# A change to a kernel

A Trainium2 kernel in raw Bass. Each change is traced through the code before it is run; then its result is given, and at the end why.

## The inputs

From the reference program:

~~~python
kernel_name = 'mk_prb_d1_jaxref_r8_73d949'
_drawn_inputs = setup_inputs
def setup_inputs(seed: int=0):
    np.random.seed(seed)
    _w = jnp.asarray
    def _L0_attn_setup():
        import jax, jax.numpy as jnp
        import numpy as np
        from math import sqrt
        ROPE_BASE = 6000.0
        def _rope_tables(seq_len, rope_dim, dtype):
            inv_freq = 1.0 / ROPE_BASE ** (jnp.arange(0, rope_dim, 2, dtype=jnp.float32) / rope_dim)
            t = jnp.arange(seq_len, dtype=jnp.float32)
            freqs = jnp.outer(t, inv_freq)
            emb = jnp.concatenate([freqs, freqs], axis=-1)
            return (jnp.cos(emb).astype(dtype), jnp.sin(emb).astype(dtype))
        def _rotate_half(x):
            x1, x2 = jnp.split(x, 2, axis=-1)
            return jnp.concatenate([-x2, x1], axis=-1)
        key = jax.random.key(seed)
        k1, k2, k3 = jax.random.split(key, 3)
        B, S, D = (2, 256, 128)
        H, DK = (16, 64)
        x = jax.random.normal(k1, (B, S, D), dtype=jnp.float32)
        W_qkv = jax.random.normal(k2, (3, H, DK, D), dtype=jnp.float32) * 0.02
        W_o = jax.random.normal(k3, (D, H * DK), dtype=jnp.float32) * 0.02
        return {'x': x, 'W_qkv': W_qkv, 'W_o': W_o}
    _L0_attn_in = _L0_attn_setup()
    def _L0_ffn_setup():
        import jax, jax.numpy as jnp
        import numpy as np
        TOP_K = 2
        key = jax.random.key(seed)
        ks = jax.random.split(key, 5)
        B, T, D, F, E = (2, 256, 128, 512, 8)
        x = jax.random.normal(ks[0], (B, T, D), dtype=jnp.float32)
        router_w = jax.random.normal(ks[1], (D, E + 1), dtype=jnp.float32) * 0.02
        router_b = jax.random.normal(ks[2], (E + 1,), dtype=jnp.float32) * 0.02
        w1 = jax.random.normal(ks[3], (E, D, F), dtype=jnp.float32) * 0.02
        w2 = jax.random.normal(ks[4], (E, F, D), dtype=jnp.float32) * 0.02
        return {'x': x, 'router_w': router_w, 'router_b': router_b, 'w1': w1, 'w2': w2}
    _L0_ffn_in = _L0_ffn_setup()
    _d = {'L0_attn_x': _L0_attn_in['x'], 'L0_attn_W_qkv': _L0_attn_in['W_qkv'], 'L0_attn_W_o': _L0_attn_in['W_o'], 'L0_ffn_router_w': _L0_ffn_in['router_w'], 'L0_ffn_router_b': _L0_ffn_in['router_b'], 'L0_ffn_w1': _L0_ffn_in['w1'], 'L0_ffn_w2': _L0_ffn_in['w2']}
    _x0 = _d['L0_attn_x']
    _d['L0_attn_x'] = jax.random.normal(jax.random.fold_in(jax.random.key(seed), 1), (32, 256, 128), dtype=_x0.dtype)
    del _x0
    return _d
def setup_inputs(seed=0):
    import zlib
    import numpy as np
    out = dict(_drawn_inputs(seed))
    spreads = {}
    factors = {'L0_ffn_router_b': 4.64,
     'L0_ffn_w1': 5.693,
     'L0_ffn_w2': 5.602,
     'L0_attn_W_qkv': 2.808,
     'L0_attn_W_o': 2.831}
    for name, (base, spread) in spreads.items():
        noise = np.random.default_rng([zlib.crc32(name.encode()), seed]).standard_normal(out[name].shape)
        drawn = base * np.exp(spread * noise) if base else spread * noise
        out[name] = jnp.asarray(drawn.astype(out[name].dtype))
    for name, factor in factors.items():
        out[name] = (out[name] * factor).astype(out[name].dtype)
    return out
~~~

## The kernel

This version passes the check below. Parts that the changes do not touch are left out, as marked.

~~~python
from contextlib import ExitStack
import concourse.bass as bass
from concourse import mybir
F32 = mybir.dt.float32
F16 = mybir.dt.float16
I16 = mybir.dt.int16
I32 = mybir.dt.int32
ALU = mybir.AluOpType
ACT = mybir.ActivationFunctionType
AX = mybir.AxisListType
P = 128
B, SEQ, D = 32, 256, 128
H, DK = 16, 64
ROPE = DK // 2
E, F = 8, 512
NT = B * SEQ // P
TPS = SEQ // P
# ... lines 18 to 20 left out
TOP = 2
MID = B // 2
PER = NT // MID
EARLY = 4
ET = 2 * P
MAX_T = NT * P // ET
TILES = TOP * NT * P // ET + E
SPARE = P
ROWS = SPARE + TILES * ET
BODY = 4
# ... lines 31 to 35 left out
W_SCALE = 64.0
UNSCALE = 1.0 / W_SCALE
EPS = 1e-5
MASKED = 3.0e38
PW = P + 2 * P
PROLOGUE = [("rest", 0), ("rest", 1), ("rope", 0), ("rope", 1), ("rest", 2), ("rest", 3), ("rope", 2), ("rope", 3),
            ("v_low", 0), ("v_low", 1)]
BESIDE = [
    [("rest", 0)], [("rope", 0)], [("rest", 1)], [("rope", 1)],
    [("rest", 2)], [("rope", 2)], [("rest", 3)], [("rope", 3)],
# ... lines 46 to 60 stand in the diff
    out = []
    for s, units in enumerate(BESIDE):
        for kind, j in units:
            if (at in FILLS and kind == "y") or (at == FINAL and kind in NEXT):
# ... lines 65 to 72 left out
def attention_and_experts(nc, x, wqk, wvo, rw, rb, experts, tables, sorted_x, sorted_y, out):
    with ExitStack() as ctx:
        def sb(name, shape, dt):
            return ctx.enter_context(nc.sbuf_tensor(name, shape, dt))
        def sem(name):
            return ctx.enter_context(nc.semaphore(name))
# ... lines 79 to 89 left out
        rw_lo = sb("rw_lo", [P, E + 1], F16)
        rb_all = sb("rb_all", [P, E + 1], F32)
        gates = sb("gates", [P, NT, TOP], F32)
        slots = sb("slots", [P, NT, TOP], I32)
        body_experts = sb("body_experts", [1, TILES // BODY], I16)
        stage = sb("stage", [P, BACKS, D], F32)
        rows_at = sb("rows_at", [P, PER * TOP], I32)
        lane_i = sb("lane_i", [P, 1], I32)
        grid_i = sb("grid_i", [P, TILES], I32)
        ident = sb("ident", [P, P], F32)
        rank = sb("rank", [P, E + 1], F32)
        neg_mean = sb("neg_mean", [P, NT], F32)
        rstd = sb("rstd", [P, NT], F32)
        small = sb("small", [P, 4, NT], F32)
        half = sb("half", [P, NT], F32)
        arena = sb("arena", [P, 26 * 1024], F32)
        def view(at, words, dt=F32):
            v = arena[:, at:at + words]
            return v if dt == F32 else v.bitcast(dt)
        STACK0, V, ROT, W, STACK1, PART, OT0, OT1, TURNED, ROPED, MASKS = (
            n * 1024 for n in (0, 4, 6, 7, 11, 15, 19, 21, 23, 24, 25))
        raw_qk = view(OT0, 16 * P).rearrange("p (g n) -> p g n", n=P)
        raw_vo = view(OT1, 2 * H * DK)
        xn = [view(PART + i * 2048, 2048).rearrange("p (t d) -> p t d", d=D) for i in range(2)]
        prob, logit, pick0, pick1 = (view(STACK1 + i * 576, 576).rearrange("p (t e) -> p t e", e=E + 1) for i in range(4))
        below, ones = view(STACK1 + 2304, P), view(STACK1 + 2304 + P, P)
        zero_rows = view(STACK1 + 2304 + 2 * P, D)
        scan = [view(STACK1 + 2688 + i * 512, 512) for i in range(2)]
        by_slot = view(STACK1 + 576, 512).rearrange("p (t e) -> p t e", e=E)
        fills = view(STACK1, E * MAX_T).rearrange("p (s k) -> p s k", k=MAX_T)
        names, at = {}, STACK1 + 3712
        for name, words in (("held", E), ("behind_all", 2 * E), ("tiles", E), ("base", E), ("first_tile", E + 1),
                            ("lane", 1), ("grid", TILES), ("bounds", MAX_T), ("owner", TILES), ("packed", TILES // BODY)):
            names[name] = view(at, words)
            at += words
        assert at <= PART
        held, behind_all, tiles, base, first_tile = (names[n] for n in ("held", "behind_all", "tiles", "base", "first_tile"))
        lane, grid, bounds, owner_f, packed = (names[n] for n in ("lane", "grid", "bounds", "owner", "packed"))
        k_stack, q_stack = ([view(of + at, 2048, F16).rearrange("p (r l u n) -> p r l u n", r=GRP, l=2, u=2)
                             for of in (STACK0, STACK1)] for at in (0, 2048))
        v_sb = view(V, 2048).rearrange("p (t n) -> p t n", t=TPS)
        q_part, k_part = (view(at, 2048, F16).rearrange("p (c l u n) -> p c l u n", c=4, l=2, u=2) for at in (PART, PART + 2048))
        ot_hi = [view(at, 1024, F16).rearrange("p (j t) -> p j t", j=8) for at in (OT0, OT1)]
        ot_lo = [view(at + 1024, 1024, F16).rearrange("p (j t) -> p j t", j=8) for at in (OT0, OT1)]
        by_cos, by_sin = (view(TURNED + i * 512, 512).rearrange("p (c t) -> p c t", c=2) for i in range(2))
        roped = [view(ROPED + i * 512, 512).rearrange("p (c t) -> p c t", c=2) for i in range(2)]
        probs = sb("probs", [P, 4, PW], F32)
# ... lines 137 to 144 stand in the diff
        w_all = view(W, E * 2 * F, F16).rearrange("p (e l k f) -> p e l k f", e=E, l=2, k=2)
        w_hi, w_lo = w_all[:, :, 0, :, :], w_all[:, :, 1, :, :]
        hid = [view(OT1 + i * 512, 512) for i in range(4)]
        hid_hi = [view(TURNED + i * 512, 512, F16).rearrange("p (f t) -> p f t", f=FB) for i in range(2)]
        hid_lo = [view(ROPED + i * 512, 512, F16).rearrange("p (f t) -> p f t", f=FB) for i in range(2)]
        xs = [view(OT0 + i * 256, 256).rearrange("p (k d) -> p k d", d=D) for i in range(BODY)]
        xs_hi = [view(OT0 + 1024 + i * 128, 128, F16) for i in range(2)]
        xs_lo = [view(OT0 + 1280 + i * 128, 128, F16) for i in range(2)]
        ys = [stage[:, 2 * i:2 * i + 2, :] for i in range(2)]
# ... lines 154 to 159 stand in the diff
        wqk_in, wvo_in, const_in = sem("wqk_in"), sem("wvo_in"), sem("const_in")
        raw_in = [sem(f"raw_in{e}") for e in range(E)]
        raw_hi, split = sem("raw_hi"), sem("split")
        zeroed, made = sem("zeroed"), sem("made")
        dv = sem("dv")
        mean_done, squared, var_done, rstd_done, xn_done = (sem(n) for n in ("mean_done", "squared", "var_done", "rstd_done", "xn_done"))
        xT_ready, xT_hi, xT_done, logits_ready, exp_logits = (sem(n) for n in ("xT_ready", "xT_hi", "xT_done", "logits_ready", "exp_logits"))
        logits_done, mixed = sem("logits_done"), sem("mixed")
        cleared, held_ready, behind_ready, routed = (sem(n) for n in ("cleared", "held_ready", "behind_ready", "routed"))
        send_ready, sent = sem("send_ready"), sem("sent")
        pj_ready = sem("pj_ready")
        rest_hi, rest_lo = sem("rest_hi"), sem("rest_lo")
        turn_done, rope_sum, rope_hi = (sem(n) for n in ("turn_done", "rope_sum", "rope_hi"))
        q_rope_lo, k_rope_lo = sem("q_rope_lo"), sem("k_rope_lo")
# ... lines 174 to 183 stand in the diff
        xs_ready, xs_high, xs_done = (sem(n) for n in ("xs_ready", "xs_high", "xs_done"))
        h_ready, h_gelu, h_hi, h_hi_act, h_lo, y2_ready, y2_done = (sem(n) for n in (
            "h_ready", "h_gelu", "h_hi", "h_hi_act", "h_lo", "y2_ready", "y2_done"))
        ys_out = [sem(f"ys_out{i}") for i in range(2)]
        rows_ready = sem("rows_ready")
# ... lines 189 to 195 stand in the diff
        def head_rows(unit, c):
            g = 8 * (unit // 2) + 4 * (c // 2) + 2 * (unit % 2)
            dims = slice(c % 2 * 16, c % 2 * 16 + 16)
# ... lines 199 to 219 left out
        def parts(kind, j):
            of, first_c = q_part if j < 2 else k_part, 0 if kind == "rope" else 2
# ... lines 222 to 224 left out
        def owner(kind, b):
# ... lines 226 to 240 left out
        def _(sp):
# ... lines 242 to 308 left out
            def body(n, last):
                for k in range(BODY):
# ... lines 311 to 316 left out
                    rows = sorted_y[at:at + ET, :] if isinstance(i, int) else sorted_y[bass.ds(at, ET), :]
                    sp.dma_start(rows.rearrange("(k p) d -> p k d", p=P), ys[k % 2]).then_inc(ys_out[k % 2], 16)
# ... lines 319 to 323 left out
            sp.wait_ge(stored, 16 * 2 * (B - MID))
        @block.gpsimd
        def _(pool):
            pool.dma_start(rw_f[:], rw).then_inc(const_in, 16)
            pool.dma_start(rb_all[:], rb.rearrange("(a e) -> a e", a=1).broadcast_to([P, E + 1])).then_inc(const_in, 16)
            half_rope = ROPE // 2
            for rot, n in ((rot_q, 0), (rot_k, 1)):
                for f, row in ((0, 0), (1, half_rope)):
                    pool.dma_start(rot[:, f, :], tables[n, row:row + half_rope, f * SEQ:(f + 1) * SEQ].unsqueeze(0)
                                   .broadcast_to([P // half_rope, half_rope, SEQ])).then_inc(const_in, 16)
            nc.gpsimd.memset(ident[:], 0.0).then_inc(zeroed, 1)
            nc.gpsimd.memset(causal[:], 0.0).then_inc(zeroed, 1)
            nc.gpsimd.memset(half[:], -0.5).then_inc(zeroed, 1)
# ... lines 337 to 342 left out
            nc.gpsimd.affine_select(out=ident[:], in_=ident[:], compare_op=ALU.not_equal, fill=1.0, base=0,
                                    pattern=[[-1, P]], channel_multiplier=1).then_inc(made, 1)
            for at in (0, 2 * P):
                nc.gpsimd.affine_select(out=causal[:, at:at + P], in_=causal[:, at:at + P], compare_op=ALU.is_ge,
                                        fill=MASKED, base=0, pattern=[[-1, P]], channel_multiplier=1).then_inc(made, 1)
            nc.gpsimd.affine_select(out=below, in_=below, compare_op=ALU.is_gt, fill=0.0, base=0,
# ... lines 349 to 354 stand in the diff
                nc.gpsimd.tensor_tensor(rstd[:, ts], small[:, 0, ts], half[:, ts], ALU.pow).then_inc(rstd_done, 1)
            def rope_add(j, m):
                if j >= 2:
# ... lines 358 to 363 left out
                nc.gpsimd.tensor_tensor(r[:, 1, :], by_cos[:, 1, :], by_sin[:, 0, :], ALU.add).then_inc(rope_sum, 1)
            for j in range(ROPES):
                rope_add(j, 0)
            for e in range(EARLY):
                pool.wait_ge(raw_hi, 4 + e)
                nc.gpsimd.tensor_scalar(raw_e[e], raw_e[e], W_SCALE, 1.0, ALU.mult, ALU.mult).then_inc(early_scaled, 1)
            for e in range(EARLY):
# ... lines 371 to 381 stand in the diff
                    in_=stage[:, i // TOP, :], in_offset=None).then_inc(sent, 16)
            def gather(k):
                nc.gpsimd.indirect_dma_start(
                    out=stage[:, k % BACKS, :], out_offset=None, in_=sorted_y[0:ROWS, :],
                    in_offset=bass.IndirectOffsetOnAxis(ap=rows_at[:, k:k + 1], axis=0)).then_inc(gathered[k % BACKS], 16)
            def sample(b, parity, at):
# ... lines 388 to 405 stand in the diff
                    if sends:
                        send(SEND_AT.index(s))
# ... lines 408 to 415 stand in the diff
                pool.wait_ge(done, 16 * TILES // 2)
            latter_samples(pool, sample)
            rest_of(B - 1)
        @block.scalar
        def _(act):
            def raw(dst, src):
                nc.scalar.activation(dst, src, ACT.Copy, scale=W_SCALE).then_inc(raw_hi, 1)
            def square(i):
                act.wait_ge(mean_done, i + 1)
                for t in range(LC):
                    at = i * LC + t
                    last = nc.scalar.activation(xn[i % 2][:, t, :], acc[:, at, :], ACT.Square, bias=neg_mean[:, at:at + 1],
                                                accum_out=small[:, 2, at:at + 1])
                last.then_inc(squared, 1)
            def xT_high(i):
                for q in range(LQ):
                    n = i * LQ + q
                    act.wait_ge(xT_ready, n + 1)
                    nc.scalar.activation(xnT_hi[:, n * 512:(n + 1) * 512], bank[n % 4][:], ACT.Copy).then_inc(xT_hi, 1)
# ... lines 435 to 449 left out
            def rest_high(j, u, psum, m, staged_before):
# ... lines 451 to 455 left out
                nc.scalar.activation(parts("rest", j)[0], both(psum), ACT.Copy,
                                     scale=-UNSCALE / 8 if j < 2 else UNSCALE).then_inc(rest_hi, 1)
            def rope_high(j, m):
                act.wait_ge(rope_sum, ROPES * m + j + 1)
                nc.scalar.activation(parts("rope", j)[0], roped[j % 2], ACT.Copy).then_inc(rope_hi, 1)
            def v_copy(kind, t, u, psum, done):
                if done is not None:
                    act.wait_ge(pv_done, done)
                act.wait_ge(pj_ready, u + 1)
                at = 0 if kind == "v_low" else 512
                nc.scalar.activation(v_sb[:, t, at:at + 512], psum[:], ACT.Copy, scale=UNSCALE).then_inc(v_ready, 1)
# ... lines 467 to 474 left out
            nc.scalar.activation(prob, logit, ACT.Exp).then_inc(exp_logits, 1)
            def split_high(e):
                act.wait_ge(raw_in[e], 16)
                nc.scalar.activation(w_hi[:, e, :, :], raw_e[e].rearrange("p (k f) -> p k f", k=2),
                                     ACT.Copy, scale=W_SCALE).then_inc(raw_hi, 1)
            for e in range(EARLY):
                split_high(e)
            def t_evict(G, s):
                act.wait_ge(t_ready, G + 1)
# ... lines 484 to 501 stand in the diff
                    act.wait_ge(early_low, EARLY)
                for s in range(H):
                    for kind, j, u, psum, n in beside(b, at, s - 1):
                        if kind == "rest":
                            rest_high(j, u, psum, b + 1, True)
# ... lines 507 to 513 stand in the diff
                        if kind == "rope":
                            rope_high(j, b + 1)
# ... lines 516 to 526 stand in the diff
                split_high(e)
            rest_of(MID - 1)
            def xs_part(i, k):
                act.wait_ge(xs_ready, i + 1)
                if not (isinstance(i, int) and i < 2):
                    act.wait_ge(h_ready, 2 * i - 2)
                nc.scalar.activation(xs_hi[k % 2], XB[k % 2][:, 0:ET], ACT.Copy).then_inc(xs_high, 1)
            def output(i, k, first):
                act.wait_ge(y2_ready, i + 1)
                if not first:
                    act.wait_ge(ys_out[k % 2], 16 * (i // 2) if isinstance(i, int) else 8 * (i - k % 2))
                nc.scalar.activation(ys[k % 2].rearrange("p k d -> p (k d)"), YB[k % 2][:, 0:ET], ACT.Copy).then_inc(y2_done, 1)
            def body(n, first, last):
                for k in range(BODY):
# ... lines 541 to 543 left out
                    for j in range(2):
# ... lines 545 to 547 left out
                        nc.scalar.activation(hid[k % 2 * 2 + j], HB[k % 2 * 2 + j][:], ACT.Gelu, scale=UNSCALE).then_inc(h_gelu, 1)
# ... lines 549 to 551 left out
                    nc.scalar.activation(hid_hi[k % 2][:, 2:4, :].rearrange("p f t -> p (f t)"), hid[k % 2 * 2 + 1],
                                         ACT.Copy).then_inc(h_hi_act, 1)
# ... lines 554 to 564 left out
        def _(dve):
            steps = [0]
            def step(ins):
                steps[0] += 1
                ins.then_inc(dv, 1)
                dve.wait_ge(dv, steps[0])
# ... lines 571 to 597 left out
            for i in range(NL):
# ... lines 599 to 601 left out
                if i == 1:
                    low(rw_lo[:], rw_f[:], rw_hi[:], 1).then_inc(split, 1)
                    for at, of in WQK:
                        hi, lo = by_head(wqk_hi[:, at, :]), by_head(wqk_lo[:, at, :])
# ... lines 606 to 613 left out
            def router_softmax():
                dve.wait_ge(logits_ready, 1)
                bias = rb_all[:].unsqueeze(1).broadcast_to([P, NT // 2, E + 1])
# ... lines 617 to 623 left out
                nc.vector.tensor_tensor(logit, logit, per_expert(best), ALU.subtract).then_inc(logits_done, 1)
# ... lines 625 to 644 left out
            def router_slots():
# ... lines 646 to 648 left out
                while d < NT:
                    nc.vector.tensor_copy(dst[:, :, 0:d], src[:, :, 0:d])
                    step(nc.vector.tensor_tensor(dst[:, :, d:NT], src[:, :, d:NT], src[:, :, 0:NT - d], ALU.add))
                    src, dst = dst, src
                    d *= 2
                nc.vector.tensor_copy(held, src[:, :, NT - 1]).then_inc(held_ready, 1)
                dve.wait_ge(made, MADE)
                nc.vector.tensor_copy(lane, lane_i[:])
                step(nc.vector.tensor_copy(grid, grid_i[:]))
                step(nc.vector.tensor_scalar(bounds, grid[:, 0:MAX_T], float(ET), None, ALU.mult))
                dve.wait_ge(behind_ready, 1)
                step(nc.vector.tensor_copy(behind_all, bank[6][:, 0:2 * E]))
                behind, count = behind_all[:, 0:E], behind_all[:, E:2 * E]
                step(nc.vector.tensor_tensor(fills, count.unsqueeze(2).broadcast_to([P, E, MAX_T]),
                                             bounds.unsqueeze(1).broadcast_to([P, E, MAX_T]), ALU.is_gt))
# ... lines 664 to 687 left out
            def router_mix():
                step(nc.vector.tensor_tensor(small[:, 0, :], skip, rstd[:], ALU.mult))
                step(nc.vector.tensor_tensor(small[:, 1, :], small[:, 0, :], neg_mean[:], ALU.mult))
                step(nc.vector.tensor_scalar(small[:, 2, :], small[:, 0, :], 1.0, None, ALU.add))
                nc.vector.tensor_copy(small[:, 3, :], small[:, 2, :]).then_inc(routed, 1)
            def row(v, tile):
# ... lines 694 to 707 stand in the diff
                former, own = (rows_at[:, 4 * i:4 * i + 4].rearrange("p (t n) -> p t n", n=TOP) for i in range(2))
                nc.vector.tensor_copy(former, tile_slots((b - MID) * TPS, TPS))
                nc.vector.tensor_copy(own, tile_slots(b * TPS, TPS)).then_inc(rows_ready, 1)
            def combine(b, k):
# ... lines 712 to 714 left out
                if n > 0:
                    dve.wait_ge(combined, TOP * PER * u + k)
# ... lines 717 to 719 left out
                nc.vector.scalar_tensor_tensor(a, stage[:, k % BACKS, :], row(gates, tile)[:, n:n + 1], a,
                                               ALU.mult, ALU.add).then_inc(combined, 1)
# ... lines 722 to 728 left out
            def turn(j, u, psum, m):
# ... lines 730 to 735 left out
                nc.vector.tensor_tensor(by_sin, both(psum), sin, ALU.mult).then_inc(turn_done, 1)
            def rest_low(j, psum, m):
                dve.wait_ge(rest_hi, 4 * m + j + 1)
                hi, lo = parts("rest", j)
                nc.vector.scalar_tensor_tensor(lo, both(psum), -UNSCALE / 8 if j < 2 else UNSCALE, hi,
                                               ALU.mult, ALU.subtract).then_inc(rest_lo, 1)
            def rope_low(j, m):
                dve.wait_ge(rope_hi, ROPES * m + j + 1)
                hi, lo = parts("rope", j)
                nc.vector.tensor_tensor(lo, roped[j % 2], hi, ALU.subtract).then_inc(q_rope_lo if j < 2 else k_rope_lo, 1)
# ... lines 746 to 756 left out
            dve.wait_ge(zeroed, ZEROED)
            router_choice(0, pick0)
            router_choice(1, pick1)
# ... lines 760 to 786 stand in the diff
                else:
                    dve.wait_ge(combined, TOP * PER * (b - MID) + TOP * PER)
                dve.wait_ge(pj_ready, u + 1)
                a = row(acc, b * TPS + t)
                nc.vector.scalar_tensor_tensor(a, psum[:, 0:D], UNSCALE, a, ALU.mult, ALU.add).then_inc(y_done, 1)
# ... lines 792 to 794 left out
            def sample(b, parity, at):
                for s in range(H):
                    G = 16 * b + s
# ... lines 798 to 800 left out
                    for kind, j, u, psum, n in beside(b, at, s - 1):
                        if kind == "rope":
                            turn(j, u, psum, b + 1)
                        elif kind == "rest":
                            rest_low(j, psum, b + 1)
                        elif kind == "y":
                            y_add(b - 1, j, u, psum, at in (FORMER, TURN))
# ... lines 808 to 818 stand in the diff
                        if s == 0:
                            call_rows(b, at)
                            mix(b)
# ... lines 822 to 836 stand in the diff
            former_samples(dve, sample)
            rest_of(MID - 1, TURN)
            dve.wait_ge(y_done, TPS * MID)
            for e in range(EARLY, E):
                split_low(e)
            def xs_part(i, k):
# ... lines 843 to 845 left out
                nc.vector.tensor_tensor(xs_lo[k % 2], XB[k % 2][:, 0:ET], xs_hi[k % 2], ALU.subtract).then_inc(xs_done, 1)
            def hidden_parts(i, k, first):
                for j in range(2):
# ... lines 849 to 852 left out
                    hi, lo = (v[k % 2][:, 2 * j:2 * j + 2, :].rearrange("p f t -> p (f t)") for v in (hid_hi, hid_lo))
                    if j == 0:
                        nc.vector.tensor_copy(hi, h).then_inc(h_hi, 1)
# ... lines 856 to 858 left out
                    nc.vector.tensor_tensor(lo, h, hi, ALU.subtract).then_inc(h_lo, 1)
# ... lines 860 to 873 left out
        def _(pe):
            mm = nc.tensor.matmul
# ... lines 876 to 900 left out
            def unit(kind, j, b, parity, dst, free):
                if free is not None:
                    pe.wait_ge(*free)
                if kind == "y":
                    pe.wait_ge(o_done, 8 * b + 8)
# ... lines 906 to 922 left out
            pe.wait_ge(made, MADE)
            pe.wait_ge(held_ready, 1)
            mm(bank[6][:, 0:E], below, held, start=True, stop=True)
            mm(bank[6][:, E:2 * E], ones, held, start=True, stop=True).then_inc(behind_ready, 1)
            def scores(b, s, parity, at_first):
# ... lines 928 to 931 left out
                if not (at_first and s < 2):
                    pe.wait_ge(s_masked, 16 * b + s)
                for qs, at, w in ((slice(0, P), 0, P), (slice(P, SEQ), P, SEQ)):
                    for n, (ql, kl) in enumerate(LO_HI):
                        for h in range(2):
                            rows = slice(64 * h, 64 * h + 64)
                            last = mm(SC[h][:, at:at + w], q_stack[parity][rows, r, ql, u, qs], k_stack[parity][rows, r, kl, u, 0:w],
# ... lines 939 to 957 stand in the diff
                    rows = slice(64 * i, 64 * i + 64)
                    vs = slice(s * DK, (s + 1) * DK)
                    mm(PV[j % 2][rows, :], v_sb[:, 0, vs], probsT[:, s % 4, 0:SEQ], start=True, stop=False)
                    mm(PV[j % 2][rows, P:SEQ], v_sb[:, 1, vs], probsT[:, s % 4, SEQ:PW], start=False, stop=True).then_inc(pv_done, 1)
            def sample(b, parity, at):
                for s in range(H):
# ... lines 964 to 985 stand in the diff
            former_samples(pe, sample)
            rest_of(MID - 1, TURN)
            def tokens(i, k):
                if not (isinstance(i, int) and i < 2):
                    pe.wait_ge(xs_done, i - 1)
                pe.wait_ge(xs_in[k % BODY], 4 * (i - k % BODY) + 16)
# ... lines 992 to 1015 left out
            def two_bodies(n, first, last):
                words = body_experts[:].bitcast(I32)
                packed = pe.value_load(words[0:1, n:n + 1] if isinstance(n, int) else words[0:1, bass.ds(n, 1)],
# ... lines 1019 to 1044 left out
def rotation_tables(np):
    inv = (1.0 / np.power(np.float32(6000.0), np.arange(0, ROPE, 2, dtype=np.float32) / np.float32(ROPE))).astype(np.float32)
# ... lines 1047 to 1052 left out
def kernel(**inputs):
# ... lines 1054 to 1060 left out
    for which in (0, 1):
        for part in (slice(0, ROPE), slice(ROPE, DK)):
            groups += [wqkv[which, GRP * g:GRP * g + GRP, part].reshape(P, D) for g in range(NG)]
    for which in (0, 1):
# ... lines 1065 to 1081 left out
    sorted_x, sorted_y = (nc.dram_tensor(n, (ROWS, D), F32, kind="Internal").ap() for n in ("sorted_x_dram", "sorted_y_dram"))
# ... lines 1083 to 1085 left out
~~~

## The check

Each version is built for the chip and then run in the instruction-level simulator with its race detector on. The run must end, and the outputs must be finite and agree with the reference within bounds. A version can fail by a data race, a semaphore race, a deadlock, NaN or inf, wrong values, a read of memory that it has not written, or a refusal by the build. The simulator fills memory that was never written with NaN and refuses most reads of bytes that still belong to an earlier tile.

## Change 1, to the kernel above

~~~diff
--- before.py
+++ after.py
@@ -46,15 +46,17 @@
     [("v_high", 0)], [], [("v_high", 1)], [("y", 0)],
     [("y", 1)], [("v_low", 0)], [("v_low", 1)], [],
 ]
-SEND_AT = [1, 3, 5, 7, 9, 11, 12, 14]
-GATHER_AT = [1, 3, 5, 7, 9, 10, 11, 13]
+SEND_AT = [1, 3, 5, 7, 9, 11, 13, 15]
+DISPATCH_AT = [0, 8]
+GATHER_AT = [1, 3, 5, 7, 9, 9, 11, 13]
 COMBINE_AT = [3, 5, 7, 9, 11, 12, 13, 15]
 NEXT = ("rest", "rope", "v_low")
 PJ_BANKS = 2
 ROPES = 4
 STACKED = 16
 LO_HI = ((1, 0), (0, 1), (0, 0))
-INV_LAG, T_LAG, OUT_LAG, PV_LAG, O_LAG = 2, 3, 4, 5, 6
+T_LAG, OUT_LAG, INV_LAG, PV_LAG, O_LAG, SCALE_LAG, SPLIT_LAG = 3, 4, 4, 5, 6, 7, 8
+SUMS = 8
 OPENING, FORMER, TURN, REOPEN, LATTER, FINAL = range(6)
 FILLS = (OPENING, REOPEN)
 def units_of(at):
@@ -137,8 +139,12 @@
         masked = view(MASKS, 2 * PW).rearrange("p (i n) -> p i n", i=2)
         probsT = sb("probsT", [P, 4, PW], F32)
         neg_max = sb("neg_max", [P, 2, TPS], F32)
-        total = sb("total", [P, 4, TPS], F32)
-        inv_total = sb("inv_total", [P, 4, TPS], F32)
+        total = sb("total", [P, SUMS, TPS], F32)
+        inv_total = sb("inv_total", [P, SUMS, TPS], F32)
+        inv_parts = sb("inv_parts", [P, 2, SUMS, TPS], F16)
+        ident_h = sb("ident_h", [P, P], F16)
+        pause = sb("pause", [P, 1], F32)
+        o_whole = sb("o_whole", [P, 2, SEQ], F32)
         rot_q, rot_k = (view(ROT + i * 512, 2 * SEQ).rearrange("p (f t) -> p f t", f=2) for i in range(2))
         causal = sb("causal", [P, PW], F32)
         raw_e = [view((OT0 if e < EARLY else PART) + e % EARLY * 2 * F, 2 * F) for e in range(E)]
@@ -154,6 +160,7 @@
         bank = [ctx.enter_context(nc.psum_tensor(f"bank{i}", [P, 512], F32)) for i in range(8)]
         PJ, SC, TP = bank[0:2], bank[2:4], bank[4:6]
         PV = [b[:, 0:SEQ] for b in bank[6:8]]
+        INV = [b[:, SEQ:2 * SEQ] for b in bank[6:8]]
         LG = bank[6:8]
         XB, HB, YB = bank[0:2], bank[2:6], bank[6:8]
         x_in = [sem(f"x_in{i}") for i in range(NL)]
@@ -174,10 +181,11 @@
         v_ready = sem("v_ready")
         q_stacked = [sem(f"q_stacked{r}") for r in range(GRP)]
         k_stacked = [sem(f"k_stacked{r}") for r in range(GRP)]
-        s_ready, s_masked, exp_done, inv_done, p_ready, t_ready, pv_done = (sem(n) for n in (
-            "s_ready", "s_masked", "exp_done", "inv_done", "p_ready", "t_ready", "pv_done"))
+        s_ready, s_masked, exp_done, inv_done, t_ready, pv_done = (sem(n) for n in (
+            "s_ready", "s_masked", "exp_done", "inv_done", "t_ready", "pv_done"))
+        inv_hi, inv_ready, inv_turned = (sem(n) for n in ("inv_hi", "inv_ready", "inv_turned"))
         t_out = [sem("t_out_dve"), sem("t_out_act")]
-        o_hi, o_done = sem("o_hi"), sem("o_done")
+        o_out, o_scaled, o_hi, o_done = sem("o_out"), sem("o_scaled"), sem("o_hi"), sem("o_done")
         y_done = sem("y_done")
         early_scaled, early_low = sem("early_scaled"), sem("early_low")
         xs_in = [sem(f"xs_in{i}") for i in range(BODY)]
@@ -189,7 +197,7 @@
         gathered = [sem(f"gathered{i}") for i in range(BACKS)]
         combined, stored = sem("combined"), sem("stored")
         block = ctx.enter_context(nc.Block())
-        MADE = 6
+        MADE = 7
         ZEROED = 3 + E + 1 + 3
         x_tiles = x.rearrange("b (t p) d -> p (b t) d", p=P)
         out_tiles = out.rearrange("b (t p) d -> p (b t) d", p=P)
@@ -349,6 +357,8 @@
                                     pattern=[[1, P]], channel_multiplier=-1).then_inc(made, 1)
             nc.gpsimd.iota(lane_i[:], pattern=[[0, 1]], base=0, channel_multiplier=1).then_inc(made, 1)
             nc.gpsimd.iota(grid_i[:], pattern=[[1, TILES]], base=0, channel_multiplier=0).then_inc(made, 1)
+            pool.wait_ge(made, MADE - 1)
+            nc.gpsimd.tensor_copy(ident_h[:], ident[:]).then_inc(made, 1)
             for i in range(NL):
                 ts = slice(i * LC, (i + 1) * LC)
                 pool.wait_ge(var_done, i + 1)
@@ -371,11 +381,13 @@
                 pool.wait_ge(early_scaled, e + 1)
                 nc.gpsimd.tensor_tensor(w_lo[:, e, :, :], raw_e[e].rearrange("p (k f) -> p k f", k=2), w_hi[:, e, :, :],
                                         ALU.subtract).then_inc(early_low, 1)
-            def scale(G, s):
-                pool.wait_ge(inv_done, G + 1)
-                p0, p1 = probs[:, s % 4, 0:P], probs[:, s % 4, P:PW]
-                nc.gpsimd.tensor_tensor(p0, p0, inv_total[:, s % 4, 0:1].broadcast_to([P, P]), ALU.mult)
-                nc.gpsimd.tensor_scalar(p1, p1, inv_total[:, s % 4, 1:2], 1.0, ALU.mult, ALU.mult).then_inc(p_ready, 1)
+            def o_split(J, j, parity):
+                pool.wait_ge(o_scaled, J + 1)
+                nc.gpsimd.tensor_tensor(pause[:], half[:, 0:1], half[:, 0:1], ALU.add)
+                hi, lo = ot_hi[parity][:, j, :], ot_lo[parity][:, j, :]
+                nc.gpsimd.tensor_copy(hi, o_whole[:, j % 2, :]).then_inc(o_hi, 1)
+                pool.wait_ge(o_hi, J + 1)
+                nc.gpsimd.tensor_tensor(lo, o_whole[:, j % 2, :], hi, ALU.subtract).then_inc(o_done, 1)
             def send(i):
                 nc.gpsimd.indirect_dma_start(
                     out=sorted_x, out_offset=bass.IndirectOffsetOnAxis(ap=rows_at[:, i:i + 1], axis=0),
@@ -388,18 +400,20 @@
                 for s in range(H):
                     sends = at in (OPENING, FORMER, TURN) and s in SEND_AT
                     gathers = at in (REOPEN, LATTER, FINAL) and s in GATHER_AT
-                    if sends and s == SEND_AT[0]:
-                        pool.wait_ge(send_ready, b + 1)
-                    elif sends:
-                        pool.wait_ge(sent, 16 * (PER * TOP * b + SEND_AT.index(s)))
+                    if sends:
+                        i = SEND_AT.index(s)
+                        if i % PER == 0:
+                            pool.wait_ge(send_ready, 2 * b + i // PER + 1)
+                        if not (at == OPENING and i == 0):
+                            pool.wait_ge(sent, 16 * (PER * TOP * b + i))
                     if gathers:
                         u, k = b - MID, GATHER_AT.index(s)
                         if k == 0:
                             pool.wait_ge(rows_ready, u + 1)
                         if not (at == REOPEN and k < BACKS):
                             pool.wait_ge(combined, TOP * PER * u + k - BACKS + 1)
-                    if not (at in FILLS and s < INV_LAG):
-                        scale(16 * b + s - INV_LAG, s - INV_LAG)
+                    if not (at in FILLS and s < SPLIT_LAG) and (s - SPLIT_LAG) % 2 == 1:
+                        o_split(8 * b + (s - SPLIT_LAG - 1) // 2, (s - SPLIT_LAG) % H // 2, parity if s >= SPLIT_LAG else 1 - parity)
                     for kind, j, u, psum, n in beside(b, at, s - 1):
                         if kind == "rope":
                             rope_add(j, b + 1)
@@ -408,8 +422,9 @@
                     if gathers:
                         gather(GATHER_AT.index(s))
             def rest_of(b):
-                for lag in range(INV_LAG, 0, -1):
-                    scale(16 * b + 16 - lag, H - lag)
+                for s in range(H, H + SPLIT_LAG):
+                    if (s - SPLIT_LAG) % 2 == 1:
+                        o_split(8 * b + (s - SPLIT_LAG - 1) // 2, (s - SPLIT_LAG) // 2, b % 2)
             former_samples(pool, sample)
             rest_of(MID - 1)
             for done in ys_out:
@@ -484,18 +499,22 @@
                 if not (isinstance(G, int) and G < 4):
                     act.wait_ge(pv_done, G - 3)
                 nc.scalar.activation(probsT[:, s % 4, :], TP[s % 2][:, 0:PW], ACT.Copy).then_inc(t_out[1], 1)
-            def o_high(G, s, parity):
-                act.wait_ge(pv_done, G + 1)
-                nc.scalar.activation(ot_hi[parity][:, s // 2, :], PV[s // 2 % 2], ACT.Copy).then_inc(o_hi, 1)
+            def o_copy(J, j):
+                act.wait_ge(pv_done, 2 * J + 2)
+                if not (isinstance(J, int) and J < 2):
+                    act.wait_ge(o_done, J - 1)
+                nc.scalar.activation(o_whole[:, j % 2, :], PV[j % 2], ACT.Copy).then_inc(o_out, 1)
             def exps(b, s, at_first):
                 G = 16 * b + s
                 act.wait_ge(s_masked, G + 1)
                 if not (at_first and s < 4):
                     act.wait_ge(t_ready, G - 3)
+                if not (at_first and s < SUMS) and s % 2 == 0:
+                    act.wait_ge(inv_done, 8 * b + (s - SUMS) // 2 + 1)
                 for t, (at, w) in enumerate(((0, P), (P, 2 * P))):
                     last = nc.scalar.activation(probs[:, s % 4, at:at + w], masked[:, s % 2, at:at + w], ACT.Exp,
                                                 bias=neg_max[:, s % 2, t:t + 1], scale=-1.0,
-                                                accum_out=total[:, s % 4, t:t + 1])
+                                                accum_out=total[:, s % SUMS, t:t + 1])
                 last.then_inc(exp_done, 1)
             def sample(b, parity, at):
                 if at == OPENING:
@@ -507,7 +526,7 @@
                         elif kind in ("v_low", "v_high"):
                             v_copy(kind, j, u, psum, (16 * b + 8 if kind == "v_low" else None if at == OPENING else 16 * b))
                     if not (at in FILLS and s < O_LAG) and (s - O_LAG) % 2 == 1:
-                        o_high(16 * b + s - O_LAG, (s - O_LAG) % H, parity if s >= O_LAG else 1 - parity)
+                        o_copy(8 * b + (s - O_LAG - 1) // 2, (s - O_LAG) % H // 2)
                     if not (at in FILLS and s < OUT_LAG) and (s - OUT_LAG) % 4 != 0:
                         t_evict(16 * b + s - OUT_LAG, (s - OUT_LAG) % 4)
                     for kind, j, u, psum, n in beside(b, at, s - 2):
@@ -516,11 +535,11 @@
                     exps(b, s, at == OPENING)
             def rest_of(b):
                 t_evict(16 * b + 13, 1)
-                o_high(16 * b + 11, H - 5, b % 2)
+                o_copy(8 * b + 5, 5)
                 t_evict(16 * b + 14, 2)
                 t_evict(16 * b + 15, 3)
-                o_high(16 * b + 13, H - 3, b % 2)
-                o_high(16 * b + 15, H - 1, b % 2)
+                o_copy(8 * b + 6, 6)
+                o_copy(8 * b + 7, 7)
             former_samples(act, sample)
             act.wait_ge(s_ready, 8 * MID)
             for e in range(EARLY, E):
@@ -694,14 +713,16 @@
                 return v[:, tile, :] if isinstance(tile, int) else v[:, bass.ds(tile, 1), :].rearrange("p a d -> p (a d)")
             def tile_slots(first, n):
                 return slots[:, first:first + n, :] if isinstance(first, int) else slots[:, bass.ds(first, n), :]
-            def dispatch(b):
+            def dispatch(b, part):
                 if not (isinstance(b, int) and b == 0):
-                    dve.wait_ge(sent, 16 * PER * TOP * b)
-                for t in range(PER):
+                    dve.wait_ge(sent, 16 * PER * (TOP * b + part - 1))
+                n = PER // 2
+                for t in range(n * part, n * part + n):
                     tile = b * PER + t
                     nc.vector.tensor_scalar(stage[:, t, :], row(acc, tile), row(neg_mean[:].unsqueeze(2), tile),
                                             row(rstd[:].unsqueeze(2), tile), ALU.add, ALU.mult)
-                nc.vector.tensor_copy(rows_at[:].rearrange("p (t n) -> p t n", n=TOP), tile_slots(b * PER, PER)).then_inc(send_ready, 1)
+                rows = rows_at[:, PER * part:PER * part + PER].rearrange("p (t n) -> p t n", n=TOP)
+                nc.vector.tensor_copy(rows, tile_slots(b * PER + n * part, n)).then_inc(send_ready, 1)
             def call_rows(b, at):
                 if at == REOPEN:
                     dve.wait_ge(sent, 16 * TOP * NT)
@@ -760,27 +781,40 @@
             router_slots()
             router_mix()
             def mask(b, s, at_fill):
-                G = 16 * b + s
-                dve.wait_ge(s_ready, 8 * b + s // 2 + 1)
-                if not (at_fill and s < INV_LAG):
-                    invert(G - INV_LAG, s - INV_LAG)
+                if s % 2 == 0:
+                    dve.wait_ge(s_ready, 8 * b + s // 2 + 1)
+                    if not (at_fill and s < INV_LAG):
+                        invert(8 * b + (s - INV_LAG) // 2, (s - INV_LAG) % H // 2)
                 for t, (at, w) in enumerate(((0, P), (P, 2 * P))):
                     last = nc.vector.tensor_tensor_reduce(
                         out=masked[:, s % 2, at:at + w], in0=SC[s % 2][:, at:at + w], in1=causal[:, at:at + w],
                         scale=1.0, scalar=MASKED, op0=ALU.add, op1=ALU.min, accum_out=neg_max[:, s % 2, t:t + 1])
                 last.then_inc(s_masked, 1)
-            def invert(G, s):
-                dve.wait_ge(exp_done, G + 1)
-                nc.vector.reciprocal(inv_total[:, s % 4, :], total[:, s % 4, :]).then_inc(inv_done, 1)
+                if s % 2 == 0 and not (at_fill and s < INV_LAG):
+                    split_inverse(8 * b + (s - INV_LAG) // 2, (s - INV_LAG) % H // 2)
+            def invert(J, j):
+                dve.wait_ge(exp_done, 2 * J + 2)
+                of = slice(2 * j % SUMS, 2 * j % SUMS + 2)
+                nc.vector.reciprocal(inv_total[:, of, :], total[:, of, :]).then_inc(inv_done, 1)
+            def split_inverse(J, j):
+                of = slice(2 * j % SUMS, 2 * j % SUMS + 2)
+                inv, hi, lo = inv_total[:, of, :], inv_parts[:, 0, of, :], inv_parts[:, 1, of, :]
+                dve.wait_ge(inv_done, J + 1)
+                if not (isinstance(J, int) and J < SUMS // 2):
+                    dve.wait_ge(inv_turned, J - SUMS // 2 + 1)
+                nc.vector.tensor_scalar(hi, inv, W_SCALE, None, ALU.mult).then_inc(inv_hi, 1)
+                dve.wait_ge(inv_hi, J + 1)
+                nc.vector.scalar_tensor_tensor(lo, inv, W_SCALE, hi, ALU.mult, ALU.subtract).then_inc(inv_ready, 1)
             def t_evict(G, s):
                 dve.wait_ge(t_ready, G + 1)
                 if not (isinstance(G, int) and G < 4):
                     dve.wait_ge(pv_done, G - 3)
                 nc.vector.tensor_copy(probsT[:, s % 4, :], TP[s % 2][:, 0:PW]).then_inc(t_out[0], 1)
-            def o_low(J, s, parity):
-                dve.wait_ge(o_hi, J + 1)
-                j = s // 2
-                nc.vector.tensor_tensor(ot_lo[parity][:, j, :], PV[j % 2], ot_hi[parity][:, j, :], ALU.subtract).then_inc(o_done, 1)
+            def o_scale(J, j):
+                dve.wait_ge(o_out, J + 1)
+                dve.wait_ge(inv_turned, J + 1)
+                nc.vector.scalar_tensor_tensor(o_whole[:, j % 2, :], INV[j % 2], UNSCALE, o_whole[:, j % 2, :],
+                                               ALU.mult, ALU.mult).then_inc(o_scaled, 1)
             def y_add(b, t, u, psum, former):
                 if former:
                     dve.wait_ge(mixed, b + 1)
@@ -808,11 +842,11 @@
                     for kind, j, u, psum, n in beside(b, at, s - 3):
                         if kind == "rope":
                             rope_low(j, b + 1)
-                    if not (at in FILLS and s < O_LAG) and (s - O_LAG) % 2 == 1:
-                        o_low(8 * b + (s - O_LAG - 1) // 2, (s - O_LAG) % H, parity if s >= O_LAG else 1 - parity)
+                    if not (at in FILLS and s < SCALE_LAG) and (s - SCALE_LAG) % 2 == 1:
+                        o_scale(8 * b + (s - SCALE_LAG - 1) // 2, (s - SCALE_LAG) % H // 2)
                     if at in (OPENING, FORMER, TURN):
-                        if s == 0:
-                            dispatch(b)
+                        if s in DISPATCH_AT:
+                            dispatch(b, DISPATCH_AT.index(s))
                         if s == 0 and at != OPENING:
                             mix(b - 1)
                     else:
@@ -822,15 +856,15 @@
                         if s in COMBINE_AT:
                             combine(b, COMBINE_AT.index(s))
             def rest_of(b, at):
-                parity = b % 2
-                invert(16 * b + 14, H - 2)
                 t_evict(16 * b + 12, 0)
-                invert(16 * b + 15, H - 1)
-                o_low(8 * b + 5, H - 5, parity)
-                o_low(8 * b + 6, H - 3, parity)
+                for j in (6, 7):
+                    invert(8 * b + j, j)
+                    split_inverse(8 * b + j, j)
+                    o_scale(8 * b + j - 2, j - 2)
+                o_scale(8 * b + 6, 6)
                 if at == TURN:
                     mix(b)
-                o_low(8 * b + 7, H - 1, parity)
+                o_scale(8 * b + 7, 7)
                 for t in range(TPS):
                     n = len(units_of(at)) + t
                     y_add(b, t, unit_base(b, at) + n, PJ[n % PJ_BANKS], at == TURN)
@@ -939,19 +973,29 @@
                                       start=(n == 0), stop=(n == 2))
                 last.then_inc(s_ready, 1)
             def transposes(G, s, free):
-                pe.wait_ge(p_ready, G + 1)
+                pe.wait_ge(exp_done, G + 1)
                 if free is not None:
                     pe.wait_ge(*free)
                 for k in range(3):
                     last = nc.tensor.transpose(TP[s % 2][:, k * P:(k + 1) * P], probs[:, s % 4, k * P:(k + 1) * P], ident[:])
                 last.then_inc(t_ready, 1)
+            def turn_sums(b, j):
+                pe.wait_ge(inv_ready, 8 * b + j + 1)
+                if not (isinstance(b, int) and b == 0 and j < 2):
+                    pe.wait_ge(o_scaled, 8 * b + j - 1)
+                for t in range(TPS):
+                    for l in range(2):
+                        for i in range(2):
+                            of = inv_parts[:, l, 2 * j % SUMS + i, t:t + 1].broadcast_to([P, DK])
+                            last = mm(INV[j % 2][64 * i:64 * i + 64, t * P:(t + 1) * P], of, ident_h[:], start=(l == 0), stop=(l == 1))
+                last.then_inc(inv_turned, 1)
             def attend(b, j, at):
                 if j % 4 == 0:
                     pe.wait_ge(v_ready, 4 * b + (2 if j == 0 else 4))
                 if at == REOPEN and j == 0:
                     pe.wait_ge(y2_done, TILES)
                 if not (at == OPENING and j < 2):
-                    pe.wait_ge(o_done, 8 * b + j - 1)
+                    pe.wait_ge(o_out, 8 * b + j - 1)
                 for i in range(2):
                     s = 2 * j + i
                     pe.wait_ge(*evicted(b, s))
@@ -964,22 +1008,23 @@
                     G = 16 * b + s
                     if s % 2 == 0:
                         scores(b, s, parity, at == OPENING)
+                    ended = (b, s - PV_LAG) if s > PV_LAG else (b - 1, s - PV_LAG + H)
+                    ends = ended[1] % 2 == 1 and not (at in FILLS and s <= PV_LAG)
+                    if ends:
+                        attend(ended[0], ended[1] // 2, at)
+                        turn_sums(ended[0], ended[1] // 2)
                     for kind, j, u, psum, n in beside(b, at, s):
                         unit(kind, j, owner(kind, b), parity if kind == "v_high" else 1 - parity, psum, before(b, at, n))
                     if not (at in FILLS and s < T_LAG):
                         transposes(G - T_LAG, (s - T_LAG) % 4, None if at == OPENING and s < T_LAG + 2 else
                                    evicted(b, s - T_LAG - 2) if s >= T_LAG + 2 else evicted(b - 1, s - T_LAG - 2 + H))
-                    if (s - PV_LAG) % 2 == 1:
-                        if s > PV_LAG:
-                            attend(b, (s - PV_LAG) // 2, at)
-                        elif at not in FILLS:
-                            attend(b - 1, (s - PV_LAG + H) // 2, at)
             def rest_of(b, at):
                 for s in range(H, H + PV_LAG):
                     if s < H + T_LAG:
                         transposes(16 * b + s - T_LAG, (s - T_LAG) % 4, evicted(b, s - T_LAG - 2))
                     if (s - PV_LAG) % 2 == 1:
                         attend(b, (s - PV_LAG) // 2, at)
+                        turn_sums(b, (s - PV_LAG) // 2)
                 for t in range(TPS):
                     n = len(units_of(at)) + t
                     unit("y", t, b, b % 2, PJ[n % PJ_BANKS], before(b, at, n))
~~~

### Trace

1. The hunks in order.
 - Schedules: `SEND_AT`, new `DISPATCH_AT`, `GATHER_AT`, the lags, `SUMS = 8`.
 - Buffers: `total` and `inv_total` go to 8 slots. New are `inv_parts`, `ident_h`, `pause`, `o_whole`.
 - PSUM: `INV` is columns 256:512 of banks 6 and 7, beside `PV` in columns 0:256.
 - Semaphores: `p_ready` goes; `inv_hi`, `inv_ready`, `inv_turned`, `o_out`, `o_scaled` come. `MADE` is 7.
 - Pool: writes `ident_h`; `scale` becomes `o_split`; the send waits change.
 - ACT: `o_high` becomes `o_copy`; `exps` waits on `inv_done`.
 - DVE: `dispatch` in two parts; `invert` per pair; `split_inverse`; `o_scale`.
 - PE: transposes wait on `exp_done`; `turn_sums` is new; `attend` moves and waits on `o_out`.

2. Send schedule. `SEND_AT` has eight distinct values, so i runs 0..7. `PER = NT // MID = 64 // 16 = 4`. For b=0, i=0 waits `send_ready` 1 and i=4 (s=9) waits 2; `dispatch` increments it at s=0 and s=8. Each send waits until all earlier ones are in `sent`, so that count has one meaning. Dispatch part 0 of b=1 waits 16\*4\*1 = 64, the first four sends, which free stage rows 0..1 and `rows_at[0:4]`. Part 1 waits 128, which frees the rest. This closes.

3. Gather schedule, Pool side. `GATHER_AT = [1, 3, 5, 7, 9, 9, 11, 13]` has eight entries, but 9 stands twice. The code runs `gathers = ... s in GATHER_AT` once per s, then `u, k = b - MID, GATHER_AT.index(s)`, and at the end `if gathers: gather(GATHER_AT.index(s))`. Trips: s=1,3,5,7 give k=0,1,2,3. At s=9 `index` returns the first place, k=4. s=10 is no longer a member. s=11 gives k=6 and s=13 gives k=7. Is there another call for k=5? The Pool loop prints one `gather(...)` call per s, and `rest_of` holds only `o_split`. So k=5 is never issued, in any sample from REOPEN on.

4. Consumer of k=5. DVE does `if s in COMBINE_AT: combine(b, COMBINE_AT.index(s))`, with `COMBINE_AT = [3, 5, 7, 9, 11, 12, 13, 15]`, all distinct, so k=5 is consumed at s=12. The lines of `combine` that wait on `gathered` are left out (712 to 714). The gather signals `gathered[k % BACKS]` by 16, and `combine` reads `stage[:, k % BACKS, :]`. A wait that counts every gather of that ring slot is short by one gather. In u=0 the slot of k=5 never gets its increment before the next sample.

5. Could a later gather supply the count? The next sample's first gather, k=0, waits `rows_ready` at u+1, set by DVE in `call_rows` at s=0 of that sample. DVE is still inside `combine(b, 5)` at s=12. Pool's k=6 and k=7 signal other slots if `BACKS` is 4, as the stage size suggests: `ys` uses four rows, and dispatch uses rows 0..3. Their own waits, `combined` 3 and 4 for u=0, are met by combines 0..3. After that Pool stops on an o_split or on `rows_ready`, ACT and PE stop on `s_masked`, and DVE never leaves. That is a circular stop, and it falls in REOPEN.

6. Inverse path. `split_inverse` writes hi and lo of 64/total in fp16. The total is at least about 1 because the row maximum is subtracted, so values stay at or below 64. `turn_sums` multiplies a [P, 64] step-0 column by `ident_h` [P, 128], so column n on each of 64 rows gets inv[n], summed over hi and lo. `UNSCALE` removes the 64. Both operands are fp16 in SBUF and the output is fp32 in one bank, at row 0 or 64. `ident_h` is written by Pool after `made` reaches 6, and PE has waited `MADE`.

7. Accumulate bits. The order is t, then l, then i. For t=0 both starts, one per row half, come before both accumulates, and all end before t=1 starts. The Trainium skill says a starting matmul clears the bits of the whole bank in its quadrants and not the data. PV is complete by then, since `attend` precedes `turn_sums`. Values survive.

8. Reuse of slots. `exps` at s=8 of b=0 waits `inv_done` 1, which is pair 0 inverted, before writing `total` slot 0. `inv_parts` pair J waits `inv_turned` at J-3, which is pair J-4. `o_whole[J % 2]` is rewritten after `o_done` reaches J-1, which is pair J-2 split. `o_split` waits `o_hi` before reading hi back. These close.

9. Lags, for a cycle among the new waits. Pair j is attended at PE s=2j+6; its inverse is split at DVE s=2j+4, copied by ACT at 2j+7, scaled at DVE 2j+8, and split at Pool 2j+9. `turn_sums(j)` wants `o_scaled` of pair j-2, which DVE gives at 2j+4. In the drain DVE runs `o_scale` 4 and 5 after inverting 6 and 7, and PE needs inverse 5, already split at s=14. No cycle here.

10. Bank sharing. `attend` increments `pv_done`; ACT then reads `PV[j % 2]`. PE goes on to `turn_sums(j)`, which writes `INV[j % 2]` in the same bank and all quadrants, waiting only for `inv_ready` and the `o_scaled` of pair j-2. Is there a wait on `o_out` of pair j? None is printed. Likewise, in the drain, `attend(j+2)` waits `o_out` of pair j, while DVE may still read `INV[j % 2]`. The bytes are disjoint, columns 0:256 against 256:512. The Trainium skill says that two engines on one bank and quadrant at once raise a collision even at disjoint columns. The overlap is open from OPENING on, if the detector works by bank. By bytes nothing overlaps unordered.

11. Weighing. The missing gather is certain on every schedule: k=5 has a consumer and no producer. The bank overlap would be met earlier, but depends on detection by bank. The forecast is a stop in the first REOPEN sample, with DVE waiting in the combine of k=5, and a bank conflict as the second possibility.

Verdict before the run: it deadlocks (chance of passing: 3 in 100).

### Result

The version failed with a data race.

~~~text
RaceCondition: Single-core race (core 0)
WRITE(arena) without proper synchronization with prior op READ(arena) which is Activation instruction #117, but this WRITE is only synchronized with Activation instructions through #116.
Prior Instruction I-1616 : ACT Activation wait:S[s_masked]>=2 out=[dt.float32@probs_set+384:[[1536, 128], [1, 128]], dt.float32@total_set+2:[[16, 128], [1, 1]]] in=[dt.float32@arena_set+25984:[[26624, 128], [1, 128]], dt.float32@neg_max_set+2:[[4, 128], [1, 1]], -1, 0] func=ActivationFunctionType.Exp 
Current Instruction I-4077 : DVE TENSOR_TENSOR_REDUCE_ADD_MIN out=[dt.float32@arena_set+25984:[[26624, 128], [1, 128]], dt.float32@neg_max_set+2:[[4, 128], [1, 1]]] in=[dt.float32@bank3_set:[[512, 128], [1, 128]], dt.float32@causal_set:[[384, 128], [1, 128]], 300000000000000000000000000000000000000, 1] isa_opcode=174 verify=True op_name=TENSOR_TENSOR_REDUCE_ADD_MIN rd1_en=True subdim=0 shape=CustomDveShape.TTSS imm2=0.0 row=1 perf_max=0 stateful=False 
~~~

## Trying a fix

The current instruction is DVE's mask writing `masked[:, 1, 0:P]` (arena 25\*1024+384=25984); the prior one is ACT's exp of head 1 reading it. Thus the writer is likely head 3. Before the change, `mask(s)` called `invert(G-2)`, whose `exp_done` G-1 wait also freed `masked` and `neg_max` at `s % 2`. Now `invert` runs only for even s, on pair s-4: head 2 waits for nothing there, head 3 never, head 4 only for `exp_done` 2. The cut to even s, with `INV_LAG` 4, set it off. A repair can wait for `exp_done` G-1 before every overwrite; `mask` covers both buffers and keeps pair inversion. Step 3's separate slip also needs mending: the doubled 9 in `GATHER_AT` leaves gather 5 unissued, so it becomes 10.

~~~diff
--- before.py
+++ after.py
@@ -49,5 +49,5 @@
 SEND_AT = [1, 3, 5, 7, 9, 11, 13, 15]
 DISPATCH_AT = [0, 8]
-GATHER_AT = [1, 3, 5, 7, 9, 9, 11, 13]
+GATHER_AT = [1, 3, 5, 7, 9, 10, 11, 13]
 COMBINE_AT = [3, 5, 7, 9, 11, 12, 13, 15]
 NEXT = ("rest", "rope", "v_low")
@@ -786,4 +786,6 @@
                     if not (at_fill and s < INV_LAG):
                         invert(8 * b + (s - INV_LAG) // 2, (s - INV_LAG) % H // 2)
+                if not (at_fill and s < 2):
+                    dve.wait_ge(exp_done, 16 * b + s - 1)
                 for t, (at, w) in enumerate(((0, P), (P, 2 * P))):
                     last = nc.vector.tensor_tensor_reduce(
~~~

The wait counts the exp of head G-2, the last reader of both overwritten slots. That exp itself waits only for mask G-2 and older transposes and inverses, so no cycle is expected. At REOPEN the drain has already waited for every earlier exp. All eight gathers are issued again, and gather 5 at s=10 precedes its combine at s=12. The remaining risk is the bank shared by `PV` and `INV`, unordered between ACT and PE, or a fault in left-out lines. Chance of passing: 77 in 100.

The patched version failed with a data race.

~~~text
PsumBankConflict: PSUM bank conflict (core 0): Activation READ(bank7) and the earlier PE WRITE(bank7) both use PSUM bank 7, partitions 0-31, and nothing orders them: the earlier instruction is PE instruction #524 and engine Activation is only synchronized with PE instructions through #517. Two engines may not access one 2048-byte PSUM bank within the same 32-partition quadrant at the same time, reads included and whether or not their bytes overlap (here partitions 0-63 on PE and 0-127 on Activation): the bank is one single-ported RAM per partition and the hardware does not arbitrate. On trn2 the NEFF runs to completion and NRT reports TRAINIUM_NC_ERROR_TYPE_PSUM_COLLISION (NRT_EXEC_COMPLETED_WITH_ERR, code 1004), a colliding read can return corrupted data and a colliding Activation or DVE write is mostly dropped; measured for every pairing of a PE write, an Activation read or write and a DVE read or write in one block, clean across quadrants and across banks. Order the two with a semaphore wait, or put them on different banks. (neuron-cc's scheduler fences such pairs, in a pass conco
~~~

### A second try, on top of the first

The first race no longer shows; a second fault, which it hid and step 10 found, does. The text is cut at its end. ACT, likely in `o_copy` of an odd pair, reads bank 7 synchronised through PE #517; PE #524 writes there. `attend` ends with `pv_done`, then `turn_sums` issues eight matmuls, so likely #518 to #525; #524, on partitions 0-63, is its last i=0 one. Of PE's counts, `o_copy` waits only for `pv_done`. The same slip faces `o_scale` in the drain: the next `attend` on its bank waits for `o_out`, not for the DVE read of `INV`. The order must be `attend`, `turn_sums`, ACT read, DVE read, next `attend`. Waiting in `o_copy` for `inv_turned`, and in `attend` for `o_scaled`, supplies it without holding PE between the two matmul groups.

~~~diff
--- before.py
+++ after.py
@@ -502,4 +502,5 @@
             def o_copy(J, j):
                 act.wait_ge(pv_done, 2 * J + 2)
+                act.wait_ge(inv_turned, J + 1)
                 if not (isinstance(J, int) and J < 2):
                     act.wait_ge(o_done, J - 1)
@@ -998,5 +999,5 @@
                     pe.wait_ge(y2_done, TILES)
                 if not (at == OPENING and j < 2):
-                    pe.wait_ge(o_out, 8 * b + j - 1)
+                    pe.wait_ge(o_scaled, 8 * b + j - 1)
                 for i in range(2):
                     s = 2 * j + i
~~~

Both readers now stand between the PE writes of one pair and those of the next pair on that bank: `o_scale` already follows `o_out`. `turn_sums` already waited for the same `o_scaled` count, so moving it to `attend` asks for nothing later. Pair j's sums need DVE step 2j+4, before ACT's copy at 2j+7, and the drain also closes. The remaining risk lies in counts or bank uses in left-out lines and in faults still hidden behind this one. Chance of passing: 80 in 100.

The patched version passed the check.

The passing run confirms that the two ordering patches together clear both reports; it ran on no chip, and the `GATHER_AT` edit was not tested alone. The patches cure the faults. They give up overlap of `mask` s with exp s-2, of the copy with `turn_sums`, and, in the drain, of the next `attend` on a bank with the DVE read of `INV`; more slots of `masked` and `neg_max` would allow the first again without a race. The forecast's "moving it to `attend`" is false: the wait also stays in `turn_sums`, now redundant.

## Why change 1 failed

The first rule: a slot may be rewritten only once its last read is ordered before the write, for example by a wait that counts the reader or by one that counts something ordered after it. Before the change the per-step `invert` gave that wait to `masked` and `neg_max` as a side effect. At s=2 slot 0 was probably covered by accident, through the `rest_hi` wait in `rest_low`; nothing covered s=3.

The second rule: two engines on one PSUM bank and quadrant need an order even at disjoint bytes. The second message states it; before the change the printed attention code made no use of the upper halves of banks 6 and 7.

A chip is exposed to the first fault too: the Trainium skill's overview says engines run in parallel and unsynchronized access to the same memory is a real hazard. Mask values and `neg_max` could change under the exponential.

The trace in hindsight. Step 8 holds for the slots that it names, but it is incomplete. It checked slots of `total`, `inv_parts` and `o_whole`, then wrote "These close", without visiting `masked[:, s % 2, ...]` or `neg_max[:, s % 2, ...]`. The removed wait at odd s was never listed with what it protected. Comparing the old `invert(G - INV_LAG, s - INV_LAG)` with `if s % 2 == 0:` and the lag of 4, at s=3, would have shown it.

Steps 3 to 5 found a real omission. It belongs to REOPEN, after both races; its hang was not run, and the patched version does not have it.

Step 10's last sentence, "By bytes nothing overlaps unordered", holds for banks 6 and 7 but not for `masked`. Its bank overlap was real, and the second run reported it once the first race was gone. It left open whether the detector works by bank; that run shows that it does.

Step 11 and the verdict were wrong about the result: they ranked a late hang, called certain although the waits of `combine` are in left-out lines, above an earlier unordered access.

To carry over. When a per-step wait becomes a per-pair wait with a longer lag, list every buffer that the old wait protected, including ones the new code does not resize, and recount slots against the wait at both even and odd steps. When a PSUM bank gets a second use, order the accesses of different engines by bank and 32-partition quadrant, not by bytes.
